# A change to a kernel

A Trainium2 kernel in raw Bass. Each change is traced through the code before it is run; then its result is given, and at the end why.

## The inputs

From the reference program:

~~~python
kernel_name = 'mk_xattn_ffn_d1_seqx_r8_2f834d'
~~~

The reference program's inputs, by name, type and shape:

~~~text
x: float32 [32, 128, 128]
ctx_1024: float32 [32, 128, 128]
L0_xattn_wq_w: float32 [16, 128, 8]
L0_xattn_wq_b: float32 [16, 8]
L0_xattn_wk_w: float32 [16, 128, 8]
L0_xattn_wk_b: float32 [16, 8]
L0_xattn_wv_w: float32 [16, 128, 8]
L0_xattn_wv_b: float32 [16, 8]
L0_xattn_wo_w: float32 [128, 128]
L0_xattn_wo_b: float32 [128]
L0_ffn_norm_w: float32 [128]
L0_ffn_w1: float32 [512, 128]
L0_ffn_w3: float32 [512, 128]
L0_ffn_w2: float32 [128, 512]
L0_ffn_gate_w: float32 [8, 128]
L0_ffn_a1: float32 [8, 16, 128]
L0_ffn_b1: float32 [8, 512, 16]
L0_ffn_a3: float32 [8, 16, 128]
L0_ffn_b3: float32 [8, 512, 16]
L0_ffn_a2: float32 [8, 16, 512]
L0_ffn_b2: float32 [8, 128, 16]
~~~

## The kernel

This version passes the check below. Parts that the changes do not touch are left out, as marked.

~~~python
from contextlib import ExitStack
import concourse.bass as bass
from concourse import mybir
F32 = mybir.dt.float32
F32R = mybir.dt.float32r
BF16 = mybir.dt.bfloat16
U32 = mybir.dt.uint32
ALU = mybir.AluOpType
ACT = mybir.ActivationFunctionType
AX_X = mybir.AxisListType.X
BATCH, SEQ, D = 32, 128, 128
HEADS, DK = 16, 8
FF, EXPERTS, RANK, TOP = 512, 8, 16, 2
ER = EXPERTS * RANK
P = 128
TILES = 4
BLK = TILES * SEQ
BLOCKS = BATCH // TILES
CHUNKS = FF // P
LN_EPS, RMS_EPS = 1e-5, 1e-6
LORA_SCALE = 32.0 / 16.0
STEPS = [(0, 0), (1, 0), (0, 1), (1, 1), (2, 0), (3, 0), (2, 1), (3, 1)]
SILU_RING = 4
TERMS = ((0, 0), (0, 1), (1, 0))
class Signal:
    def __init__(self, sem, per_block):
        self.sem, self.per_block = sem, per_block
    def of(self, block, n=None):
        return block * self.per_block + (self.per_block if n is None else n)
def build_program(nc: bass.Bass, x, ctx_t, wq, wq_b, wkv, wkv_b, wo_t, wo_b, norm_w, gate_t, w1_t, w3_t,
                  w2_t, a1_t, a3_t, a2_t, b1, b3, b2, head_mask, identity, expert_iota, out):
    with ExitStack() as ctx:
        def sb(name, shape, dt=F32):
            return ctx.enter_context(nc.sbuf_tensor(name, shape, dt))
        def psum(name):
            return ctx.enter_context(nc.psum_tensor(name, [P, BLK], F32))
        def sem(name):
            return ctx.enter_context(nc.semaphore(name))
        def signal(name, per_block=1):
            return Signal(sem(name), per_block)
# ... lines 41 to 59 left out
        w13 = [sb("w13_hi", [P, 2, FF], F32R), sb("w13_lo", [P, 2, FF], F32R)]
        a13_raw = sb("a13_raw", [P, 2, ER])
        a13 = [sb("a13_hi", [P, 2, ER], F32R), sb("a13_lo", [P, 2, ER], F32R)]
        b13_raw = sb("b13_raw", [P, 2, FF])
        b13 = [sb("b13_hi", [P, 2, FF], F32R), sb("b13_lo", [P, 2, FF], F32R)]
        w2a2_raw = sb("w2a2_raw", [P, CHUNKS, D + ER])
        w2a2 = [sb("w2a2_hi", [P, CHUNKS, D + ER], F32R), sb("w2a2_lo", [P, CHUNKS, D + ER], F32R)]
        b2_raw = sb("b2_raw", [P, D])
        b2_split = [sb("b2_hi", [P, D], F32R), sb("b2_lo", [P, D], F32R)]
# ... lines 69 to 111 left out
        silu = sb("silu", [P, SILU_RING, BLK])
        act_first = sb("act_first", [P, CHUNKS, BLK])
        act_second = sb("act_second", [P, 2, BLK])
        scaled = sb("scaled", [P, CHUNKS, BLK])
        total = sb("total", [P, CHUNKS, BLK])
        b_split = [sb("b_hi", [P, CHUNKS, BLK], F32R), sb("b_lo", [P, CHUNKS, BLK], F32R)]
        z_split = [sb("z_hi", [P, CHUNKS, BLK], F32R), sb("z_lo", [P, CHUNKS, BLK], F32R)]
        v_parts = sb("v_parts", [P, 2, BLK])
        v = sb("v", [P, BLK])
# ... lines 121 to 124 left out
        h3_ps = [psum("h3_ps0"), psum("h3_ps1")]
        z_ps, b_ps = psum("z_ps"), psum("b_ps")
        even_ps, odd_ps = psum("even_ps"), psum("odd_ps")
        ident_in = sem("ident_in")
# ... lines 129 to 202 left out
        act_done = signal("act_done", len(STEPS))
        scaled_done = signal("scaled_done", CHUNKS)
        total_done = signal("total_done", CHUNKS)
        b_hi_done = signal("b_hi_done", CHUNKS)
        b_lo_done = signal("b_lo_done", CHUNKS)
        z_hi_done = signal("z_hi_done", CHUNKS)
        z_lo_done = signal("z_lo_done", CHUNKS)
        a2z_mm = signal("a2z_mm")
        a2b_mm = signal("a2b_mm")
        v_part_done = signal("v_part_done", 2)
        v_done = signal("v_done")
# ... lines 214 to 220 left out
        def tile4(ap):
            return ap[:].rearrange("p (t d) -> p t d", t=TILES)
        def as_f32(ap):
            return ap.bitcast(F32)
        def all_iterations(eng, iteration):
            iteration(0, tail_too=False, late=True, early=True)
            with eng.Fori(1, BLOCKS - 2) as b:
                iteration(b, tail_too=True, late=True, early=True)
            iteration(BLOCKS - 2, tail_too=True, late=True, early=False)
            iteration(BLOCKS - 1, tail_too=True, late=False, early=False)
        block = ctx.enter_context(nc.Block())
        @block.sync
        def _(sp):
            def load(n):
                sp.wait_ge(xn_done.sem, xn_done.of(n - 1))
                sp.wait_ge(x_bias_done.sem, x_bias_done.of(n - 1))
                sp.dma_start(x_in[:].rearrange("p t d -> p (t d)"), x[:, bass.ds(n * BLK, BLK)]).then_inc(x_loaded.sem, 16)
                sp.wait_ge(kv_mm.sem, kv_mm.of(n - 1))
                sp.dma_start(ctx_in[:], ctx_t[:, bass.ds(n * BLK, BLK)]).then_inc(ctx_loaded.sem, 16)
            def store(n):
                sp.wait_ge(y_done.sem, y_done.of(n))
                sp.dma_start(out[:, bass.ds(n * BLK, BLK)], y[:].rearrange("p t d -> p (t d)")).then_inc(stored.sem, 16)
# ... lines 243 to 251 left out
            sp.dma_start(w2a2_raw[:, :, 0:D], w2_t.rearrange("(c p) d -> p c d", p=P)).then_inc(down_w_in, 16)
            sp.dma_start(w2a2_raw[:, :, D:D + ER], a2_t.rearrange("(c p) e -> p c e", p=P)).then_inc(down_w_in, 16)
            sp.dma_start(b2_raw[:], b2).then_inc(down_w_in, 16)
            def iteration(b, tail_too, late, early):
                if early:
                    load(b + 2)
                if tail_too:
                    store(b - 1)
# ... lines 260 to 262 left out
        QKV_W_IN, ATTN_W_IN, LORA_W_IN, HIDDEN_W_IN, DOWN_W_IN = 4 * 16, 4 * 16, 4 * 16, 4 * 16, 3 * 16
        @block.tensor
        def _(pe):
            def turn(dst, src):
                for t in range(TILES):
                    mm = nc.tensor.transpose(dst[:, t * P:(t + 1) * P], src[:, t, :], ident[:])
                return mm
            def by_tile(dst, stationary, moving):
                for t in range(TILES):
                    mm = nc.tensor.matmul(dst[:, t * P:(t + 1) * P], stationary(t), moving(t), start=True, stop=True)
                return mm
            def early_half(n, even, odd, after_late):
                pe.wait_ge(xn_done.sem, xn_done.of(n))
# ... lines 276 to 280 left out
                pe.wait_ge(ctx_loaded.sem, ctx_loaded.of(n))
                for half, bank in ((0, even), (1, odd)):
                    if half == 1:
                        pe.wait_ge(xn_t_done.sem, xn_t_done.of(n))
# ... lines 285 to 287 left out
                    for j in range(2):
                        t = 2 * half + j
                        mm = nc.tensor.matmul(bank[:, j * 2 * P:(j + 1) * 2 * P], ctx_in[:, t * SEQ:(t + 1) * SEQ],
                                              wkv_sb[:], start=True, stop=True)
                    mm.then_inc(kv_mm.sem, 1)
                    yield
                pe.wait_ge(xn_t_done.sem, xn_t_done.of(n))
                pe.wait_ge(kv_done.sem, kv_done.of(n, 1))
                nc.tensor.matmul(even[:], wq_sb[:], xn_t[:], start=True, stop=True).then_inc(q_mm.sem, 1)
                yield
                pe.wait_ge(kv_done.sem, kv_done.of(n))
# ... lines 299 to 308 left out
            def late_half(n, after_tail=False, after_ratio=False, after_early=False):
# ... lines 310 to 320 left out
                turn(odd_ps, tok).then_inc(tok_t_mm.sem, 1)
                yield
                pe.wait_ge(tok_t_done.sem, tok_t_done.of(n))
                by_tile(even_ps, lambda t: tok_t[:, t * P:(t + 1) * P], lambda t: gate_sb[:]).then_inc(logits_mm.sem, 1)
                yield
                pe.wait_ge(t_hi_done.sem, t_hi_done.of(n))
                pe.wait_ge(t_lo_done.sem, t_lo_done.of(n))
                for s, bank in ((0, odd_ps), (1, even_ps)):
                    if s == 1:
                        pe.wait_ge(logits_done.sem, logits_done.of(n))
                    for i, (w, m) in enumerate(TERMS):
                        mm = nc.tensor.matmul(bank[:], a13[w][:, s, :], t_split[m][:], start=(i == 0), stop=(i == 2))
                    mm.then_inc(u_mm.sem, 1)
                    yield
                for k, bank in ((0, odd_ps), (1, even_ps)):
                    if not after_early:
                        pe.wait_ge(u_hi_done.sem, u_hi_done.of(n, k + 1))
                        pe.wait_ge(u_lo_done.sem, u_lo_done.of(n, k + 1))
                    elif k == 0:
                        pe.wait_ge(kv_done.sem, kv_done.of(n + 1))
                    else:
                        pe.wait_ge(q_t_done.sem, q_t_done.of(n + 1))
                    pe.wait_ge(spread_done.sem, spread_done.of(n, k + 1))
                    by_tile(bank, lambda t: spread[:, k, t].rearrange("p e r -> p (e r)"), lambda t: ident_bf[:])\
                        .then_inc(masks_mm.sem, 1)
                    yield
                pe.wait_ge(wide_ratio_done.sem, wide_ratio_done.of(n))
                pe.wait_ge(masks_done.sem, masks_done.of(n, 1))
                turn(odd_ps, wide_ratio).then_inc(ratio_mm.sem, 1)
                yield
            def hidden(b, n, first):
                c, k = STEPS[n]
                cols = slice(c * P, (c + 1) * P)
                for s, banks, free, done in ((0, h1_ps, silu_done, h1_mm), (1, h3_ps, act_done, h3_mm)):
                    if n >= 2:
                        pe.wait_ge(free.sem, free.of(b, n - 1))
                    elif not first:
                        pe.wait_ge(free.sem, free.of(b - 1, len(STEPS) + n - 1))
                    if k == 0:
                        for i, (w, m) in enumerate(TERMS):
                            nc.tensor.matmul(banks[n % 2][:], w13[w][:, s, cols], t_split[m][:], start=(i == 0),
                                             stop=False, skip_group_check=True)
                    if s == 0 and n == 0:
                        pe.wait_ge(um_first.sem, um_first.of(b))
                    if s == 0 and n == 2:
                        pe.wait_ge(um_diff.sem, um_diff.of(b))
                    for i, (w, m) in enumerate(TERMS):
                        mm = nc.tensor.matmul(banks[n % 2][:], b13[w][:, s, cols], um[k][m][:, s, :], start=False,
                                              stop=(i == 2), skip_group_check=True)
                    mm.then_inc(done.sem, 1)
            def a2_products(b, chunks):
                for bank, cols, split, lo_done, done in ((z_ps, slice(D, D + ER), z_split, z_lo_done, a2z_mm),
                                                         (b_ps, slice(D, D + ER), b_split, b_lo_done, a2b_mm)):
                    for c in chunks:
                        pe.wait_ge(lo_done.sem, lo_done.of(b, c + 1))
                        for i, (w, m) in enumerate(TERMS):
                            mm = nc.tensor.matmul(bank[:], w2a2[w][:, c, cols], split[m][:, c, :],
                                                  start=(c == 0 and i == 0), stop=(c == CHUNKS - 1 and i == 2))
                    if chunks[-1] == CHUNKS - 1:
                        mm.then_inc(done.sem, 1)
            def w2_product(b, c):
                if c == 0:
                    pe.wait_ge(v_part_done.sem, v_part_done.of(b, 1))
                for i, (w, m) in enumerate(TERMS):
                    nc.tensor.matmul(z_ps[:], w2a2[w][:, c, 0:D], z_split[m][:, c, :], start=(c == 0 and i == 0),
                                     stop=False, skip_group_check=True)
            def b2_product(b):
                pe.wait_ge(v_hi_done.sem, v_hi_done.of(b))
                pe.wait_ge(v_lo_done.sem, v_lo_done.of(b))
                for i, (w, m) in enumerate(TERMS):
                    mm = nc.tensor.matmul(z_ps[:], b2_split[w][:], v_split[m][:], start=False, stop=(i == 2),
                                          skip_group_check=True)
                mm.then_inc(o_t_mm.sem, 1)
            def tail(b, after_early=False, after_masks=False):
                pe.wait_ge(o_t_done.sem, o_t_done.of(b))
                if after_early:
                    pe.wait_ge(ktv_done.sem, ktv_done.of(b + 2))
                if after_masks:
                    pe.wait_ge(masks_done.sem, masks_done.of(b + 1))
                for t in range(TILES):
                    mm = nc.tensor.transpose(even_ps[:, t * P:(t + 1) * P], o_t[:, t * P:(t + 1) * P], ident[:])
                mm.then_inc(y_mm.sem, 1)
            def iteration(b, tail_too, late, early):
                first = not tail_too
                late_steps = late_half(b + 1, after_tail=not first, after_ratio=first, after_early=early) \
                    if late else iter(())
                early_steps = early_half(b + 2, even_ps, odd_ps, after_late=True) if early else iter(())
                hidden(b, 0, first)
                if tail_too:
                    tail(b - 1, after_early=late, after_masks=not late)
                hidden(b, 1, first)
                next(late_steps, None)
                hidden(b, 2, first)
                next(late_steps, None)
                hidden(b, 3, first)
                hidden(b, 4, first)
                hidden(b, 5, first)
                next(late_steps, None)
                hidden(b, 6, first)
                next(late_steps, None)
                next(late_steps, None)
                hidden(b, 7, first)
                next(late_steps, None)
                next(early_steps, None)
                a2_products(b, range(CHUNKS - 1))
                next(early_steps, None)
                a2_products(b, range(CHUNKS - 1, CHUNKS))
                next(early_steps, None)
                w2_product(b, 0)
                next(early_steps, None)
                next(late_steps, None)
                w2_product(b, 1)
                next(late_steps, None)
                next(late_steps, None)
                w2_product(b, 2)
                next(early_steps, None)
                w2_product(b, 3)
                next(early_steps, None)
                b2_product(b)
                next(late_steps, None)
                next(early_steps, None)
            pe.wait_ge(ident_in, 16)
            first_early = early_half(0, even_ps, odd_ps, after_late=False)
            second_early = early_half(1, z_ps, b_ps, after_late=False)
            first_late = late_half(0)
            next(first_early)
            pe.wait_ge(qkv_w_in, QKV_W_IN)
            for _ in first_early:
                pass
            next(second_early)
            pe.wait_ge(attn_w_in, ATTN_W_IN)
            next(first_late)
            next(second_early)
            next(second_early)
            next(first_late)
            next(second_early)
            next(second_early)
            next(second_early)
            next(first_late)
            pe.wait_ge(gate_w_ready, 1)
            pe.wait_ge(ident_bf_ready, 1)
            pe.wait_ge(w_lo_ready, 1)
            for _ in first_late:
                pass
            next(second_early, None)
            pe.wait_ge(w_lo_ready, 5)
            all_iterations(pe, iteration)
            pe.wait_ge(y_done.sem, y_done.of(BLOCKS - 2))
            tail(BLOCKS - 1)
        @block.scalar
        def _(sc):
            def early_xn_t(n, odd=odd_ps):
                sc.wait_ge(xn_t_mm.sem, xn_t_mm.of(n))
                nc.scalar.copy(xn_t[:], odd[:]).then_inc(xn_t_done.sem, 1)
            def early_q(n, even=even_ps):
                sc.wait_ge(q_mm.sem, q_mm.of(n))
                nc.scalar.activation(q_t[:], even[:], ACT.Identity, bias=bq_sb[:, 0:1]).then_inc(q_t_done.sem, 1)
            def early_exp(n):
                sc.wait_ge(o_shifted.sem, o_shifted.of(n))
                nc.scalar.activation(e_o[:], e_o[:], ACT.Exp).then_inc(o_exp.sem, 1)
            def late_heads_t(n):
                sc.wait_ge(heads_t_mm.sem, heads_t_mm.of(n))
                nc.scalar.copy(heads_t[:], odd_ps[:]).then_inc(heads_t_done.sem, 1)
            def late_tok_t(n):
                sc.wait_ge(tok_t_mm.sem, tok_t_mm.of(n))
                nc.scalar.copy(tok_t[:], odd_ps[:]).then_inc(tok_t_done.sem, 1)
                nc.scalar.copy(t_split[0][:], odd_ps[:]).then_inc(t_hi_done.sem, 1)
            def late_gap(n):
                sc.wait_ge(gap_done.sem, gap_done.of(n))
                nc.scalar.activation(e_gap[:], gap[:], ACT.Exp).then_inc(e_gap_done.sem, 1)
            def late_u_hi(n, s):
                sc.wait_ge(u_mm.sem, u_mm.of(n, s + 1))
                nc.scalar.copy(u_hi[:, s, :], (odd_ps, even_ps)[s][:]).then_inc(u_hi_done.sem, 1)
            def late_spread(n, k):
                done = (onehot_done, onehot_diff)[k]
                sc.wait_ge(done.sem, done.of(n))
                src = onehot[:, 2 * k].unsqueeze(3).to_broadcast([P, TILES, EXPERTS, RANK])
                nc.scalar.copy(spread[:, k], src).then_inc(spread_done.sem, 1)
            def late_wide_ratio(n):
                sc.wait_ge(e_gap_done.sem, e_gap_done.of(n))
                nc.scalar.copy(wide_ratio[:], e_gap[:].unsqueeze(2).to_broadcast([P, TILES, P]))\
                    .then_inc(wide_ratio_done.sem, 1)
            def late_mask(n, k, first=False):
                sc.wait_ge(masks_mm.sem, masks_mm.of(n, k + 1))
                if not first:
                    sc.wait_ge(v_part_done.sem, v_part_done.of(n - 1, k + 1))
                nc.scalar.copy(masks[:, k, :], (odd_ps, even_ps)[k][:]).then_inc(masks_done.sem, 1)
            def late_ratio(n):
                sc.wait_ge(ratio_mm.sem, ratio_mm.of(n))
                nc.scalar.copy(ratio[:], odd_ps[:]).then_inc(ratio_done.sem, 1)
            def residual(b, first):
                sc.wait_ge(x1_done.sem, x1_done.of(b))
                if not first:
                    sc.wait_ge(y_done.sem, y_done.of(b - 1))
                nc.scalar.copy(res[:], x1[:]).then_inc(res_done.sem, 1)
            def silu_step(b, n):
                sc.wait_ge(h1_mm.sem, h1_mm.of(b, n + 1))
                nc.scalar.activation(silu[:, n % SILU_RING, :], h1_ps[n % 2][:], ACT.Silu).then_inc(silu_done.sem, 1)
            def high(b, c):
                sc.wait_ge(scaled_done.sem, scaled_done.of(b, c + 1))
                nc.scalar.copy(b_split[0][:, c, :], scaled[:, c, :]).then_inc(b_hi_done.sem, 1)
                sc.wait_ge(total_done.sem, total_done.of(b, c + 1))
                nc.scalar.copy(z_split[0][:, c, :], total[:, c, :]).then_inc(z_hi_done.sem, 1)
            def output_t(b):
                sc.wait_ge(o_t_mm.sem, o_t_mm.of(b))
                nc.scalar.copy(o_t[:], z_ps[:]).then_inc(o_t_done.sem, 1)
            def iteration(b, tail_too, late, early):
                if tail_too:
                    output_t(b - 1)
                silu_step(b, 0)
                silu_step(b, 1)
                if late:
                    late_heads_t(b + 1)
                residual(b, first=not tail_too)
# ... lines 535 to 539 left out
                silu_step(b, 5)
                if late:
                    late_tok_t(b + 1)
                silu_step(b, 6)
                if late:
                    late_u_hi(b + 1, 0)
                silu_step(b, 7)
                if late:
                    late_u_hi(b + 1, 1)
                high(b, 2)
                if early:
                    early_xn_t(b + 2)
                high(b, 3)
                if late:
                    late_spread(b + 1, 0)
                    late_spread(b + 1, 1)
                    late_gap(b + 1)
                    late_wide_ratio(b + 1)
                if early:
                    early_q(b + 2)
                sc.wait_ge(v_done.sem, v_done.of(b))
                nc.scalar.copy(v_split[0][:], v[:]).then_inc(v_hi_done.sem, 1)
                if late:
                    late_mask(b + 1, 0)
                    late_mask(b + 1, 1)
                    late_ratio(b + 1)
                if early:
                    early_exp(b + 2)
            sc.dma_start(ctx_in[:], ctx_t[:, 0:BLK]).then_inc(ctx_loaded.sem, 16)
# ... lines 569 to 584 left out
            early_exp(0)
            early_xn_t(1, b_ps)
            late_heads_t(0)
            sc.wait_ge(hidden_w_in, HIDDEN_W_IN)
            nc.scalar.activation(w13[0][:], w13_raw[:], ACT.Identity, scale=nw_sb[:, 0:1]).then_inc(w_hi_ready, 1)
            nc.scalar.activation(b13[0][:], b13_raw[:], ACT.Identity, scale=LORA_SCALE).then_inc(w_hi_ready, 1)
            early_q(1, z_ps)
            sc.wait_ge(down_w_in, DOWN_W_IN)
            nc.scalar.copy(w2a2[0][:], w2a2_raw[:]).then_inc(w_hi_ready, 1)
            nc.scalar.activation(b2_split[0][:], b2_raw[:], ACT.Identity, scale=LORA_SCALE).then_inc(w_hi_ready, 1)
            late_tok_t(0)
# ... lines 596 to 599 left out
            late_gap(0)
            late_mask(0, 0, first=True)
            late_mask(0, 1, first=True)
            late_wide_ratio(0)
            late_ratio(0)
# ... lines 605 to 608 left out
        def _(ve):
            def normalise(dst, src, mean_var, rs, rstd_sig, n, done):
                ve.wait_ge(rstd_sig.sem, rstd_sig.of(n))
                for t in range(TILES):
                    op = nc.vector.tensor_scalar(dst[:, t, :], src[:, t, :], mean_var[:, t, 0:1], rs[:, t:t + 1],
                                                 ALU.subtract, ALU.mult)
                op.then_inc(done.sem, 1)
            def moments(src, st, mean_var, st_sig, mv_sig, n):
                for t in range(TILES):
                    op = nc.vector.bn_stats(st[:, t, :], src[:, t, :])
                op.then_inc(st_sig.sem, 1)
                ve.wait_ge(st_sig.sem, st_sig.of(n))
                nc.vector.memset(carrier[:], 0.0)
                for t in range(TILES):
                    op = nc.vector.bn_aggr(mean_var[:, t, :], st[:, t, :])
                op.then_inc(mv_sig.sem, 1)
            def early_moments(n):
                ve.wait_ge(x_loaded.sem, x_loaded.of(n))
                moments(x_in, stats, mv, stats_done, mv_done, n)
            def early_xn(n):
                normalise(xn, x_in, mv, rstd, rstd_done, n, xn_done)
            def early_kv(n, half, banks=(even_ps, odd_ps)):
                ve.wait_ge(kv_mm.sem, kv_mm.of(n, half + 1))
                nc.vector.tensor_tensor(kv[:, 2 * half:2 * half + 2, :],
                                        banks[half][:].rearrange("p (t d) -> p t d", t=2),
                                        bkv_sb[:].unsqueeze(1).to_broadcast([P, 2, 2 * P]), ALU.add)\
                    .then_inc(kv_done.sem, 1)
            def early_ktv(n, even=even_ps):
                ve.wait_ge(ktv_mm.sem, ktv_mm.of(n))
                nc.vector.tensor_tensor(ktv[:], tile4(even), mask_sb[:].unsqueeze(1).to_broadcast([P, TILES, P]),
                                        ALU.mult).then_inc(ktv_done.sem, 1)
            def early_shift(n, odd=odd_ps, first=False):
                ve.wait_ge(o_mm.sem, o_mm.of(n))
                o = odd[:].rearrange("p (g k) -> p g k", k=DK)
                nc.vector.tensor_reduce(top_o[:], o, AX_X, ALU.max).then_inc(top_o_done.sem, 1)
                ve.wait_ge(top_o_done.sem, top_o_done.of(n))
                if not first:
                    ve.wait_ge(heads_done.sem, heads_done.of(n - 1))
                nc.vector.tensor_tensor(e_o[:], o, top_o[:].unsqueeze(2).to_broadcast([P, TILES * HEADS, DK]),
                                        ALU.subtract).then_inc(o_shifted.sem, 1)
            def late_sum(n):
                ve.wait_ge(o_exp.sem, o_exp.of(n))
                nc.vector.tensor_reduce(sum_o[:], e_o[:], AX_X, ALU.add).then_inc(sum_o_done.sem, 1)
                ve.wait_ge(sum_o_done.sem, sum_o_done.of(n))
                nc.vector.reciprocal(rec_o[:], sum_o[:]).then_inc(rec_o_done.sem, 1)
            def late_x1(n, first=False):
                ve.wait_ge(wo_mm.sem, wo_mm.of(n))
                ve.wait_ge(x_bias_done.sem, x_bias_done.of(n))
                if not first:
                    ve.wait_ge(res_done.sem, res_done.of(n - 1))
                nc.vector.tensor_tensor(x1[:], tile4(even_ps), x_bias[:], ALU.add).then_inc(x1_done.sem, 1)
                ve.wait_ge(x1_done.sem, x1_done.of(n))
                moments(x1, stats2, mv2, stats2_done, mv2_done, n)
            def late_tok(n):
                normalise(tok, x1, mv2, rstd2, rstd2_done, n, tok_done)
            def late_t_lo(n):
                ve.wait_ge(tok_t_done.sem, tok_t_done.of(n))
                ve.wait_ge(t_hi_done.sem, t_hi_done.of(n))
                nc.vector.tensor_tensor(t_split[1][:], tok_t[:], as_f32(t_split[0][:]), ALU.subtract)\
                    .then_inc(t_lo_done.sem, 1)
            def late_gate(n):
                ve.wait_ge(logits_mm.sem, logits_mm.of(n))
                nc.vector.tensor_copy(logits[:], tile4(even_ps)[:, :, 0:EXPERTS]).then_inc(logits_done.sem, 1)
                ve.wait_ge(logits_done.sem, logits_done.of(n))
                nc.vector.memset(carrier[:], 0.0)
                for t in range(TILES):
                    op = nc.vector.max(top_l[:, t, :], logits[:, t, :])
                op.then_inc(top_l_done.sem, 1)
                ve.wait_ge(top_l_done.sem, top_l_done.of(n))
                nc.vector.tensor_tensor(gap[:], top_l[:, :, 1], top_l[:, :, 0], ALU.subtract).then_inc(gap_done.sem, 1)
                for t in range(TILES):
                    op = nc.vector.max_index(top_i[:, t, :], top_l[:, t, :], logits[:, t, :])
                op.then_inc(top_i_done.sem, 1)
                ve.wait_ge(top_i_done.sem, top_i_done.of(n))
                for k in range(TOP):
                    op = nc.vector.tensor_tensor(onehot[:, k], iota_sb[:].unsqueeze(1).to_broadcast([P, TILES, EXPERTS]),
                                                 top_i[:, :, k:k + 1].to_broadcast([P, TILES, EXPERTS]), ALU.is_equal)
                op.then_inc(onehot_done.sem, 1)
                ve.wait_ge(onehot_done.sem, onehot_done.of(n))
                nc.vector.tensor_tensor(onehot[:, 2], onehot[:, 1], onehot[:, 0], ALU.subtract)\
                    .then_inc(onehot_diff.sem, 1)
            def late_weight(n):
                ve.wait_ge(e_gap_done.sem, e_gap_done.of(n))
                nc.vector.tensor_scalar(den[:], e_gap[:], 1.0, None, ALU.add).then_inc(den_done.sem, 1)
                ve.wait_ge(den_done.sem, den_done.of(n))
                nc.vector.reciprocal(w_new[:], den[:]).then_inc(w0_done.sem, 1)
            def late_u_lo(n, s):
                ve.wait_ge(u_hi_done.sem, u_hi_done.of(n, s + 1))
                nc.vector.tensor_tensor(u_lo[:, s, :], (odd_ps, even_ps)[s][:], as_f32(u_hi[:, s, :]), ALU.subtract)\
                    .then_inc(u_lo_done.sem, 1)
            def late_um_first(n):
                ve.wait_ge(masks_done.sem, masks_done.of(n, 1))
                ve.wait_ge(u_lo_done.sem, u_lo_done.of(n))
                mask = masks[:, 0:1, :].to_broadcast([P, 2, BLK])
                nc.vector.tensor_tensor(um[0][0][:], as_f32(u_hi[:]), mask, ALU.mult)
                nc.vector.tensor_tensor(um[0][1][:], as_f32(u_lo[:]), mask, ALU.mult).then_inc(um_first.sem, 1)
            def hand_over(b, first):
                ve.wait_ge(w0_done.sem, w0_done.of(b))
                if not first:
                    ve.wait_ge(y_done.sem, y_done.of(b - 1))
                nc.vector.tensor_copy(w_use[:], w_new[:]).then_inc(handed_over.sem, 1)
            def act_step(b, n):
                c, k = STEPS[n]
                ve.wait_ge(silu_done.sem, silu_done.of(b, n + 1))
                ve.wait_ge(h3_mm.sem, h3_mm.of(b, n + 1))
                dst = act_first[:, c, :] if k == 0 else act_second[:, c % 2, :]
                nc.vector.tensor_tensor(dst, silu[:, n % SILU_RING, :], h3_ps[n % 2][:], ALU.mult)\
                    .then_inc(act_done.sem, 1)
            def total_step(b, c):
                ve.wait_ge(scaled_done.sem, scaled_done.of(b, c + 1))
                nc.vector.tensor_tensor(total[:, c, :], act_first[:, c, :], scaled[:, c, :], ALU.add)\
                    .then_inc(total_done.sem, 1)
            def total_low(b, c):
                ve.wait_ge(z_hi_done.sem, z_hi_done.of(b, c + 1))
                nc.vector.tensor_tensor(z_split[1][:, c, :], total[:, c, :], as_f32(z_split[0][:, c, :]), ALU.subtract)\
                    .then_inc(z_lo_done.sem, 1)
            def v_part(b, k):
                done = (a2z_mm, a2b_mm)[k]
                ve.wait_ge(done.sem, done.of(b))
                nc.vector.tensor_tensor(v_parts[:, k, :], (z_ps, b_ps)[k][:], masks[:, k, :], ALU.mult)\
                    .then_inc(v_part_done.sem, 1)
            def v_sum(b):
                ve.wait_ge(v_part_done.sem, v_part_done.of(b))
                nc.vector.tensor_tensor(v[:], v_parts[:, 0, :], v_parts[:, 1, :], ALU.add).then_inc(v_done.sem, 1)
            def v_low(b):
                ve.wait_ge(v_hi_done.sem, v_hi_done.of(b))
                nc.vector.tensor_tensor(v_split[1][:], v[:], as_f32(v_split[0][:]), ALU.subtract)\
                    .then_inc(v_lo_done.sem, 1)
            def finish(b):
                ve.wait_ge(y_mm.sem, y_mm.of(b))
                ve.wait_ge(res_done.sem, res_done.of(b))
                ve.wait_ge(handed_over.sem, handed_over.of(b))
                ve.wait_ge(stored.sem, stored.of(b))
                for t in range(TILES):
                    op = nc.vector.scalar_tensor_tensor(out=y[:, t, :], in0=even_ps[:, t * P:(t + 1) * P],
                                                        scalar=w_use[:, t:t + 1], in1=res[:, t, :], op0=ALU.mult,
                                                        op1=ALU.add)
                op.then_inc(y_done.sem, 1)
            def iteration(b, tail_too, late, early):
                act_step(b, 0)
                if late:
                    late_sum(b + 1)
                if tail_too:
                    finish(b - 1)
                hand_over(b, first=not tail_too)
                act_step(b, 1)
                act_step(b, 2)
                if late:
                    late_x1(b + 1)
                act_step(b, 3)
                total_step(b, 0)
                if late:
                    late_tok(b + 1)
                total_step(b, 1)
                total_low(b, 0)
                act_step(b, 4)
                total_low(b, 1)
                if early:
                    early_moments(b + 2)
                act_step(b, 5)
                if late:
                    late_t_lo(b + 1)
                if early:
                    early_xn(b + 2)
                act_step(b, 6)
                if late:
                    late_gate(b + 1)
                    late_u_lo(b + 1, 0)
                act_step(b, 7)
                total_step(b, 2)
                if late:
                    late_u_lo(b + 1, 1)
                total_low(b, 2)
                total_step(b, 3)
                if early:
                    early_kv(b + 2, 0)
                total_low(b, 3)
                if late:
                    late_weight(b + 1)
                v_part(b, 0)
                v_part(b, 1)
                v_sum(b)
                if early:
                    early_kv(b + 2, 1)
                v_low(b)
                if late:
                    late_um_first(b + 1)
                if early:
                    early_ktv(b + 2)
                    early_shift(b + 2)
            nc.vector.memset(gate_sb[:], 0.0).then_inc(gate_zero, 1)
            nc.vector.memset(y[:], 0.0).then_inc(stored.sem, stored.per_block)
            early_moments(0)
            early_xn(0)
            ve.wait_ge(ident_in, 16)
            nc.vector.tensor_copy(ident_bf[:], ident[:]).then_inc(ident_bf_ready, 1)
            ve.wait_ge(lora_w_in, LORA_W_IN)
            nc.vector.tensor_scalar(nw_sb[:], nw_raw[:], (1.0 + RMS_EPS) ** -0.5, None, ALU.mult).then_inc(nw_ready, 1)
            ve.wait_ge(gate_zero, 1)
            ve.wait_ge(nw_ready, 1)
            nc.vector.tensor_scalar(gate_sb[:, 0:EXPERTS], gate_raw[:], nw_sb[:, 0:1], None, ALU.mult)\
                .then_inc(gate_w_ready, 1)
            ve.wait_ge(qkv_w_in, QKV_W_IN)
            early_kv(0, 0)
            early_kv(0, 1)
            ve.wait_ge(attn_w_in, ATTN_W_IN)
            early_ktv(0)
            early_shift(0, first=True)
            def low(i, split, raw, scale):
                ve.wait_ge(w_hi_ready, i + 1)
                if scale is None:
                    op = nc.vector.tensor_tensor(split[1][:], raw[:], as_f32(split[0][:]), ALU.subtract)
                else:
                    op = nc.vector.scalar_tensor_tensor(out=split[1][:], in0=raw[:], scalar=scale,
                                                        in1=as_f32(split[0][:]), op0=ALU.mult, op1=ALU.subtract)
                op.then_inc(w_lo_ready, 1)
            early_moments(1)
            late_sum(0)
            early_xn(1)
            low(0, a13, a13_raw, nw_sb[:, 0:1])
            early_kv(1, 0, (z_ps, b_ps))
            late_x1(0, first=True)
            early_kv(1, 1, (z_ps, b_ps))
            low(1, w13, w13_raw, nw_sb[:, 0:1])
            late_tok(0)
            early_ktv(1, z_ps)
            low(2, b13, b13_raw, LORA_SCALE)
            late_t_lo(0)
            late_gate(0)
            late_u_lo(0, 0)
            late_u_lo(0, 1)
            late_um_first(0)
            late_weight(0)
            low(3, w2a2, w2a2_raw, None)
            low(4, b2_split, b2_raw, LORA_SCALE)
            early_shift(1, b_ps)
            all_iterations(ve, iteration)
            finish(BLOCKS - 1)
        @block.gpsimd
        def _(pool):
            def inverse_root(src, var_out, rs, mv_sig, var_sig, rstd_sig, n, eps):
                pool.wait_ge(mv_sig.sem, mv_sig.of(n))
                nc.gpsimd.tensor_tensor(var_out[:], src[:, :, 1], eps[:], ALU.add).then_inc(var_sig.sem, 1)
                pool.wait_ge(var_sig.sem, var_sig.of(n))
                nc.gpsimd.tensor_tensor(rs[:], var_out[:], minus_half[:], ALU.pow).then_inc(rstd_sig.sem, 1)
            def early_rstd(n):
                inverse_root(mv, var_eps, rstd, mv_done, var_done, rstd_done, n, eps_ln)
            def early_bias(n, first=False):
                pool.wait_ge(x_loaded.sem, x_loaded.of(n))
                if not first:
                    pool.wait_ge(x1_done.sem, x1_done.of(n - 1))
                nc.gpsimd.tensor_tensor(x_bias[:], x_in[:], bo_sb[:].unsqueeze(1).to_broadcast([P, TILES, D]), ALU.add)\
                    .then_inc(x_bias_done.sem, 1)
            def late_heads(n):
                pool.wait_ge(rec_o_done.sem, rec_o_done.of(n))
                nc.gpsimd.tensor_tensor(heads[:].rearrange("p t (h k) -> p (t h) k", k=DK), e_o[:],
                                        rec_o[:].unsqueeze(2).to_broadcast([P, TILES * HEADS, DK]), ALU.mult)\
                    .then_inc(heads_done.sem, 1)
            def late_rstd(n):
                inverse_root(mv2, var_eps2, rstd2, mv2_done, var2_done, rstd2_done, n, eps_rms)
            def late_um_diff(n):
                pool.wait_ge(masks_done.sem, masks_done.of(n))
                pool.wait_ge(u_lo_done.sem, u_lo_done.of(n))
                mask = masks[:, 1:2, :].to_broadcast([P, 2, BLK])
                nc.gpsimd.tensor_tensor(um[1][0][:], as_f32(u_hi[:]), mask, ALU.mult)
                nc.gpsimd.tensor_tensor(um[1][1][:], as_f32(u_lo[:]), mask, ALU.mult).then_inc(um_diff.sem, 1)
            def scale_step(b, c):
                if c == 0:
                    pool.wait_ge(ratio_done.sem, ratio_done.of(b))
                n = STEPS.index((c, 1))
                pool.wait_ge(act_done.sem, act_done.of(b, n + 1))
                nc.gpsimd.tensor_tensor(scaled[:, c, :], act_second[:, c % 2, :], ratio[:], ALU.mult)\
                    .then_inc(scaled_done.sem, 1)
            def scaled_low(b, c):
                pool.wait_ge(b_hi_done.sem, b_hi_done.of(b, c + 1))
                nc.gpsimd.tensor_tensor(b_split[1][:, c, :], scaled[:, c, :], as_f32(b_split[0][:, c, :]), ALU.subtract)\
                    .then_inc(b_lo_done.sem, 1)
            def iteration(b, tail_too, late, early):
                if late:
                    late_heads(b + 1)
                scale_step(b, 0)
                if late:
                    late_rstd(b + 1)
                scale_step(b, 1)
                scaled_low(b, 0)
                scaled_low(b, 1)
                if early:
                    early_rstd(b + 2)
                    early_bias(b + 2)
# ... lines 898 to 900 left out
                scaled_low(b, 3)
                if late:
                    late_um_diff(b + 1)
            nc.gpsimd.memset(eps_ln[:], LN_EPS)
# ... lines 905 to 908 left out
            pool.wait_ge(attn_w_in, ATTN_W_IN)
            early_bias(0, first=True)
            early_rstd(1)
            late_heads(0)
# ... lines 913 to 916 left out
_OUT = "out_dram"
def kernel(**inputs):
# ... lines 919 to 923 left out
    def heads_side_by_side(w):
        return w.transpose(1, 0, 2).reshape(D, HEADS * DK)
    arrays = {
# ... lines 927 to 936 left out
        "w1_t": ff("w1").T, "w3_t": ff("w3").T, "w2_t": ff("w2").T,
        "a1_t": ff("a1").reshape(ER, D).T, "a3_t": ff("a3").reshape(ER, D).T,
        "a2_t": ff("a2").reshape(ER, FF).T,
        "b1": ff("b1").transpose(0, 2, 1).reshape(ER, FF), "b3": ff("b3").transpose(0, 2, 1).reshape(ER, FF),
        "b2": ff("b2").transpose(0, 2, 1).reshape(ER, D),
        "head_mask": np.kron(np.eye(HEADS), np.ones((DK, DK))).astype(np.float32) * np.float32(DK ** -0.5),
        "identity": np.eye(P, dtype=np.float32),
# ... lines 944 to 947 left out
    for name, value in arrays.items():
        value = np.ascontiguousarray(value)
        feed[f"in_{name}_dram"] = value
        args.append(nc.dram_tensor(f"in_{name}_dram", value.shape, mybir.dt.from_np(value.dtype), kind="ExternalInput").ap())
    args.append(nc.dram_tensor(_OUT, (SEQ, BATCH * D), F32, kind="ExternalOutput").ap())
# ... lines 953 to 956 left out
~~~

## The check

Each version is built for the chip and then run in the instruction-level simulator with its race detector on. The run must end, and the outputs must be finite and agree with the reference within bounds. A version can fail by a data race, a semaphore race, a deadlock, NaN or inf, wrong values, a read of memory that it has not written, or a refusal by the build. The simulator fills memory that was never written with NaN and refuses most reads of bytes that still belong to an earlier tile. The race detector takes semaphore waits and drains, with what follows from them, as order. Queue order serves between TensorE's matmuls and transposes, except in the row-tile case below; on another engine it does not order a compute instruction's write after an earlier compute instruction's read, whatever the distance. It also counts as data races, when nothing orders them, two engines on one PSUM bank and 32-partition quadrant, reads included; two matmuls from different row tiles of one tiling mode into one bank and quadrant; and two Pool instructions in which different Q7 cores both read or both write the same 16 partitions, the cores being counted from each operand's start partition. A wait on an engine's compute instruction covers its earlier compute instructions. Most reads of SBUF or PSUM bytes last written under another tensor's name are refused, padding included.

## Change 1, to the kernel above

~~~diff
--- before.py
+++ after.py
@@ -368,15 +368,14 @@
                         mm = nc.tensor.matmul(banks[n % 2][:], b13[w][:, s, cols], um[k][m][:, s, :], start=False,
                                               stop=(i == 2), skip_group_check=True)
                     mm.then_inc(done.sem, 1)
-            def a2_products(b, chunks):
-                for bank, cols, split, lo_done, done in ((z_ps, slice(D, D + ER), z_split, z_lo_done, a2z_mm),
-                                                         (b_ps, slice(D, D + ER), b_split, b_lo_done, a2b_mm)):
-                    for c in chunks:
-                        pe.wait_ge(lo_done.sem, lo_done.of(b, c + 1))
-                        for i, (w, m) in enumerate(TERMS):
-                            mm = nc.tensor.matmul(bank[:], w2a2[w][:, c, cols], split[m][:, c, :],
-                                                  start=(c == 0 and i == 0), stop=(c == CHUNKS - 1 and i == 2))
-                    if chunks[-1] == CHUNKS - 1:
+            def a2_product(b, c):
+                for bank, split, lo_done, done in ((z_ps, z_split, z_lo_done, a2z_mm), (b_ps, b_split, b_lo_done, a2b_mm)):
+                    pe.wait_ge(lo_done.sem, lo_done.of(b, c + 1))
+                    for i, (w, m) in enumerate(TERMS):
+                        mm = nc.tensor.matmul(bank[:], w2a2[w][:, c, D:D + ER], split[m][:, c, :],
+                                              start=(c == 0 and i == 0), stop=(c == CHUNKS - 1 and i == 2),
+                                              skip_group_check=True)
+                    if c == CHUNKS - 1:
                         mm.then_inc(done.sem, 1)
             def w2_product(b, c):
                 if c == 0:
@@ -421,19 +420,21 @@
                 next(late_steps, None)
                 hidden(b, 7, first)
                 next(late_steps, None)
+                a2_product(b, 0)
+                a2_product(b, 1)
                 next(early_steps, None)
-                a2_products(b, range(CHUNKS - 1))
                 next(early_steps, None)
-                a2_products(b, range(CHUNKS - 1, CHUNKS))
+                a2_product(b, 2)
                 next(early_steps, None)
-                w2_product(b, 0)
                 next(early_steps, None)
-                next(late_steps, None)
-                w2_product(b, 1)
+                a2_product(b, 3)
                 next(late_steps, None)
                 next(late_steps, None)
+                next(late_steps, None)
+                w2_product(b, 0)
+                w2_product(b, 1)
+                next(early_steps, None)
                 w2_product(b, 2)
-                next(early_steps, None)
                 w2_product(b, 3)
                 next(early_steps, None)
                 b2_product(b)
@@ -748,10 +749,10 @@
                 act_step(b, 0)
                 if late:
                     late_sum(b + 1)
+                act_step(b, 1)
                 if tail_too:
                     finish(b - 1)
                 hand_over(b, first=not tail_too)
-                act_step(b, 1)
                 act_step(b, 2)
                 if late:
                     late_x1(b + 1)
@@ -763,33 +764,33 @@
                 total_low(b, 0)
                 act_step(b, 4)
                 total_low(b, 1)
+                if late:
+                    late_t_lo(b + 1)
+                act_step(b, 5)
                 if early:
                     early_moments(b + 2)
-                act_step(b, 5)
-                if late:
-                    late_t_lo(b + 1)
+                act_step(b, 6)
+                act_step(b, 7)
+                total_step(b, 2)
                 if early:
                     early_xn(b + 2)
-                act_step(b, 6)
-                if late:
+                if late:
+                    late_u_lo(b + 1, 0)
+                total_step(b, 3)
+                total_low(b, 2)
+                if late:
+                    late_u_lo(b + 1, 1)
                     late_gate(b + 1)
-                    late_u_lo(b + 1, 0)
-                act_step(b, 7)
-                total_step(b, 2)
-                if late:
-                    late_u_lo(b + 1, 1)
-                total_low(b, 2)
-                total_step(b, 3)
+                total_low(b, 3)
                 if early:
                     early_kv(b + 2, 0)
-                total_low(b, 3)
                 if late:
                     late_weight(b + 1)
+                if early:
+                    early_kv(b + 2, 1)
                 v_part(b, 0)
                 v_part(b, 1)
                 v_sum(b)
-                if early:
-                    early_kv(b + 2, 1)
                 v_low(b)
                 if late:
                     late_um_first(b + 1)
~~~

### Trace

1. Hunks, in order.
 - PE: `a2_products(b, chunks)` becomes `a2_product(b, c)`, one chunk into z_ps and then into b_ps, with `skip_group_check=True`; the lo_done waits and the a2z_mm/a2b_mm increments stay.
 - PE iteration: a2, w2, late and early steps are re-interleaved (z_ps, b_ps, even_ps, odd_ps).
 - DVE: `act_step(b, 1)` moves ahead of `finish(b - 1)` and `hand_over`.
 - DVE: late_t_lo moves before act_step 5, early_moments after it, early_xn after total_step 2, late_gate after late_u_lo 1 and total_low 2, early_kv 1 before v_part. Signals touched include logits_done, u_lo_done, z_lo_done, kv_done, xn_done, act_done.

2. a2_product. Are operands and groups still legal? `w2a2[w][:, c, D:D + ER]` is the same slice as before, 128 columns by 512 moving, one bank. For b=0, c=0 `start=True` opens z_ps and then b_ps; these are separate banks, so neither clears the other's bits. c=1..3 accumulate, with stop at c=3, i=2. The increments come on the c=3 matmul of each bank, once per block, as per_block=1 asks. The PSUM page of the Trainium skill describes clearing as per bank and quadrant, so alternating the banks is harmless. Closed by `start=(c == 0 and i == 0)`.

3. Is z_ps free at a2_product(b, 0)? Its previous reader is `output_t(b-1)`, which increments o_t_done; PE waits `o_t_done.of(b)` of the previous block in `tail(b - 1)`, earlier in the iteration. In b=0 there is no tail; z_ps was last used by second_early, which the prologue consumed, with readers in early_q(1) and early_ktv(1). Part of that path is left out, so it is not used here.

4. act_step 1 before finish. Does act_step(b,1) need something that finish releases? It waits silu_done(b,2) and h3_mm(b,2). PE issues hidden(b,1) after `tail(b - 1)`, whose waits are o_t_done(b-1) and ktv_done(b+1) (in the last iteration masks_done(b) in place of the latter), each from the previous DVE iteration or from ACT. The hidden(b,1) banks wait on the previous block's act_done. Nothing there waits for y_done(b-1), as far as printed. No cycle.

5. late_t_lo(b+1) before act_step 5. It waits tok_t_done and t_hi_done from ACT `late_tok_t(b + 1)`, which follows `silu_step(b, 5)`. That needs h1_mm(b,6), that is, hidden(b,5) on PE, whose s=0 wait is silu_done(b,4) and whose s=1 wait is act_done(b,4), satisfied by act_step 3. The tok turn waits for tok from late_tok, also earlier on DVE. act_step 5 is not needed. This place goes through.

6. late_gate moved. What waits for its output? In late_gate the first instruction reads even_ps and ends `.then_inc(logits_done.sem, 1)`; that is the only printed increment of logits_done. In late_half, for s=1:
 `pe.wait_ge(logits_done.sem, logits_done.of(n))`
comes before the matmuls into even_ps and `mm.then_inc(u_mm.sem, 1)`. So u_mm.of(n, 2) cannot be met until late_gate(n) has begun.

7. Who waits on u_mm.of(n, 2)? ACT: `late_u_hi(b + 1, 1)` waits `u_mm.of(n, s + 1)` with s=1, and in the ACT iteration it stands directly before `high(b, 2)`. high(b, 2) makes z_hi_done(b, 3). So both u_hi_done(n, 2) and z_hi_done(b, 3) lie behind logits_done(n). The ACT queue is not changed by the diff.

8. Run the new DVE order with b=0, late=True, early=True, n=1:
 - act 0..6, then act_step(0,7), which waits for hidden(0,7) on PE;
 - total_step(0,2), early_xn(2), late_u_lo(1,0), total_step(0,3);
 - `total_low(b, 2)`: waits `z_hi_done.of(0, 3)` = 3;
 - `late_u_lo(b + 1, 1)`: waits `u_hi_done.of(1, 2)`;
 - `late_gate(b + 1)`.
late_gate(1) comes after both waits on the same in-order queue. The removed order had late_gate(b+1) before late_u_lo 0 and before total_low 2.

9. Could logits_done already be high enough? The prologue runs late_gate(0) once, so the count is one block's worth. PE in iteration 0 drives late_half(1), which waits `logits_done.of(1)`, two blocks' worth. With the one increment per late_gate, and the default per_block=1 that matches it (its definition is left out, but the passing code needs one increment to satisfy one block), the count is 1 against 2. It is not met.

10. The cycle in iteration 0: DVE total_low(0,2) waits z_hi_done 3; ACT has not reached high(0,2), being held in late_u_hi(1,1) on u_mm.of(1,2); PE is held in the s=1 step on logits_done.of(1); logits_done comes from DVE late_gate(1), behind total_low(0,2). Even without that link, late_u_lo(1,1) waits u_hi_done.of(1,2) from that same held ACT instruction, a second closed loop.

11. Does the left-out part of late_half shift this? Lines 310 to 320 decide on which `next` the s=1 step falls. If it falls before hidden(0,7), DVE stalls earlier, at act_step(0,7); if after, at total_low(0,2). Either point precedes late_gate(1). The ACT lines left out lie before silu_step 5 and cannot supply logits_done.

12. The prologue is unchanged: `late_gate(0)` precedes `late_u_lo(0, 0)` and `late_u_lo(0, 1)`, so first_late passes and iteration 0 is entered.

13. Remaining places, briefly. early_xn after total_step 2 needs scaled_done(b,3) from Pool; the printed Pool order puts early_rstd and early_bias ahead of the left-out lines, and their needs (mv_done, x1_done) come earlier on DVE. act_second slot 0, rewritten by act_step 6, still follows total_step 0's wait on scaled_done(b,1). The moved early_kv 1 and the w2 steps lie past the stall.

14. Weighing: the cycle of step 10 holds on every schedule and is met in the first iteration, before the new a2 interleave's later half matters. No data race was established ahead of it. The forecast is a run that never ends, with PE, ACT and DVE waiting on one another.

Verdict before the run: it deadlocks (chance of passing: 2 in 100).

### Result

The version deadlocked.

~~~text
DeadlockException: Deadlock detected!
simulate(): machine quiescent with 61 timeline(s) still parked — deadlock:
  core 0 I-1165: parked on SemWait { wait: SyncWait { sync_type: semaphore, id: 165, ant_name: Some("u_mm"), wait_mode: sem_ge_imm, wait_value: Some(4), wait_reg: None }, receive_overhead_ns: 8 }
  core 0 I-1643: parked on SemWait { wait: SyncWait { sync_type: semaphore, id: 180, ant_name: Some("z_hi_done"), wait_mode: sem_ge_imm, wait_value: Some(3), wait_reg: None }, receive_overhead_ns: 7 }
[cut]
~~~

## Trying a fix

Step 10 found this cycle: `u_mm` 4 is ACT's `u_mm.of(1, 2)` in `late_u_hi(1, 1)`, and `z_hi_done` 3 is DVE's `total_low(0, 2)`; the remaining parked lines are cut. With the PE and ACT code as it is, a repair must raise `logits_done` before `total_low(b, 2)` and `late_u_lo(b + 1, 1)`, here by running `late_gate` ahead of both.

~~~diff
--- before.py
+++ after.py
@@ -778,8 +778,9 @@
                     late_u_lo(b + 1, 0)
                 total_step(b, 3)
+                if late:
+                    late_gate(b + 1)
                 total_low(b, 2)
                 if late:
                     late_u_lo(b + 1, 1)
-                    late_gate(b + 1)
                 total_low(b, 3)
                 if early:
~~~

`late_gate` now needs only `logits_mm`, issued before PE needs `logits_done`; that count then frees `u_mm` 4, `late_u_hi`, `high(b, 2)` and `total_low(b, 2)`. DVE already passed `total_step(0, 3)` in the failing run, so keeping it first is safe. The moved a2, early and mask steps trace through without a printed cycle, and `kv_done` precedes `v_part`. The left-out waits of `early_half` and `late_half` remain a risk for a hidden deadlock or bank race. Chance of passing: 85 in 100.

The patched version passed the check.

The run confirms the new order for this kernel in the simulator; the patched version was not run on a chip. The patch cures the fault: `logits_done` rises ahead of both waits that need it. It gives up the place of `late_gate` behind `total_low(b, 2)` and `late_u_lo(b + 1, 1)`, though `late_gate` stays behind `act_step(b, 7)` and `total_step(b, 3)`. The other moves stand; none was tested alone. The "must" above holds for `total_low(b, 2)` only while the ACT order is kept: with `high(b, 2)` ahead of `late_u_hi(b + 1, 1)`, that wait would not depend on `late_gate` (not run).

## Why change 1 failed

The deciding rule comes from the code: on one in-order queue, an increment must stand ahead of every wait that depends on it. The Trainium skill's PSUM page states that the VectorE queue is strict FIFO, and its hang page lists unsatisfiable semaphore waits as a cause of hangs. Before the change, `late_gate(b + 1)` stood ahead of both `late_u_lo` calls and of `total_low(b, 2)`. A chip would hang too (not run).

The trace in hindsight. The trace's forecast of a deadlock was right. Steps 6 to 8 decided it and hold, and step 10 closed the loop.

Step 4 is loose on one point: only the `h3_ps` bank of `hidden(b, 1)` waits the previous block's `act_done`; its `h1_ps` bank waits `silu_done`, which leaves the answer unchanged.

Step 9 rested on the left-out definition of `logits_done`. Step 11 left open whether Vector stalls at `act_step(0,7)` or at `total_low(0,2)`; the wait for `z_hi_done` 3 settles the second, so Tensor had got past `hidden(0, 7)`. Steps 2 and 3 never closed the earlier readers of `b_ps`, a gap that did not matter here.

The second loop of step 10, `late_u_lo(1,1)` ahead of `late_gate(1)`, is gone from the patched version as well, because `late_gate` now precedes both waits.

To carry over. When an instruction or helper that increments a semaphore is moved down an in-order queue, follow each of its increments through the other engines to every wait that it now stands behind.
